# A change to a kernel

A Trainium2 kernel in raw Bass. Each change is traced through the code before it is run; then its result is given, and at the end why.

## The inputs

From the reference program:

~~~python
kernel_name = 'mk_adj_resnorm_d2_adj_512_0deb7c'
_drawn_inputs = setup_inputs
def setup_inputs(seed: int = 0):
    np.random.seed(seed)
    _w = jnp.asarray
    def _rec_inputs():
        import jax
        import jax.numpy as jnp
        _gk = jax.random.key(seed)
        x = -0.0005207 + 1.001 * jax.random.normal(jax.random.fold_in(_gk, 1), (4096, 512), jnp.float32)
        _a = jax.random.bernoulli(jax.random.fold_in(_gk, 2), 0.00195312, (4096, 4096))
        _a = jnp.logical_or(_a, jnp.swapaxes(_a, -1, -2))
        _a = jnp.logical_or(_a, jnp.eye(4096, dtype=bool))
        adj = _a.astype(jnp.int32)
        return x, adj
    x, adj = _rec_inputs()
    def _L0_gnn_setup():
        import jax, jax.numpy as jnp
        import numpy as np
        ALPHA = 0.2
        NEG_FILL = -9000000000000000.0
        key = jax.random.key(seed)
        k1, k2, k3, k4 = jax.random.split(key, 4)
        N, D, H, F = (4096, 512, 8, 64)
        h = jax.random.normal(k1, (N, D), dtype=jnp.float32)
        adj = jax.random.randint(k2, (N, N), 0, 2, dtype=jnp.int32)
        W = jax.random.normal(k3, (H, D, F), dtype=jnp.float32) * (1.0 / np.sqrt(D))
        a = jax.random.normal(k4, (H, 2 * F), dtype=jnp.float32) * 0.1
        return {'h': h, 'adj': adj, 'W': W, 'a': a}
    _L0_gnn_all = _L0_gnn_setup()
    _L0_gnn_in = {k: v for k, v in _L0_gnn_all.items() if k in ('W', 'a', )}
    del _L0_gnn_all
    def _L1_gnn_setup():
        import jax, jax.numpy as jnp
        import numpy as np
        HEAD_SIZE = 8
        QK_DIM = 512
        V_DIM = 512
        N = 4096
        ATT_DIM = QK_DIM // HEAD_SIZE
        SCALE = ATT_DIM ** (-0.5)
        NEG_FILL = jnp.float32(-9000000000000000.0)
        key = jax.random.key(seed)
        k1, k2, k3, k4 = jax.random.split(key, 4)
        x1 = jax.random.normal(k1, (N, QK_DIM), dtype=jnp.float32)
        x2 = jax.random.normal(k2, (N, QK_DIM), dtype=jnp.float32)
        v = jax.random.normal(k3, (N, V_DIM), dtype=jnp.float32)
        adj = jax.random.randint(k4, (N, N), 0, 2, dtype=jnp.int32)
        return {'x1': x1, 'x2': x2, 'v': v, 'adj': adj}
    _L1_gnn_all = _L1_gnn_setup()
    _L1_gnn_in = {k: v for k, v in _L1_gnn_all.items() if k in ('x2', 'v', )}
    del _L1_gnn_all
    return {
        "x": x,
        "adj": adj,
        "L0_gnn_W": _L0_gnn_in["W"],
        "L0_gnn_a": _L0_gnn_in["a"],
        "L1_gnn_x2": _L1_gnn_in["x2"],
        "L1_gnn_v": _L1_gnn_in["v"],
    }
def setup_inputs(seed=0):
    import zlib
    import numpy as np
    out = dict(_drawn_inputs(seed))
    spreads = {}
    factors = {}
    for name, (base, spread) in spreads.items():
        noise = np.random.default_rng([zlib.crc32(name.encode()), seed]).standard_normal(out[name].shape)
        drawn = base * np.exp(spread * noise) if base else spread * noise
        out[name] = jnp.asarray(drawn.astype(out[name].dtype))
    for name, factor in factors.items():
        out[name] = (out[name] * factor).astype(out[name].dtype)
    return out
~~~

## The kernel

This version passes the check below. Parts that the changes do not touch are left out, as marked.

~~~python
from contextlib import ExitStack
import numpy as np
import concourse.bass as bass
from concourse import mybir
P = 128
ALU = mybir.AluOpType
ACT = mybir.ActivationFunctionType
F32 = mybir.dt.float32
F16 = mybir.dt.float16
BF16 = mybir.dt.bfloat16
I32 = mybir.dt.int32
AX_X = mybir.AxisListType.X
RMAX = bass.bass_isa.ReduceOp.max
SLOPE = 0.2
EPS = 1e-5
LOG_GAT_SCALE = float(10 * np.log(2.0))
LOG_ATT_SCALE = float(15 * np.log(2.0))
MASKED = -float(2.0**100)
W_UP = 256.0
LOG_W_UP = float(8 * np.log(2.0))
HALVES = ((0, 0), (1, 0), (0, 1))
def bass_gat_then_masked_attention(
    nc: bass.Bass,
# ... lines 24 to 30 left out
):
    N, D = x.shape
    H, _, F = W.shape
    C = D // P
    NT = N // P
    SUB = 4
    IB = SUB * P
    NB = N // IB
    G = 4
    F1 = F + 1
    UW = 2 * F1
    RING = 4
    GROUPS = NT // 2
    SCALE = float(F) ** -0.5
    assert D == H * F and F == 64 and N % IB == 0 and H % 2 == 0 and NT == 32
    uw_d = nc.dram_tensor("uw_scratch", (H, P, NT, 2 * UW), F16, kind="Internal").ap()
    kT_d = nc.dram_tensor("kT_scratch", (H, P, N), F16, kind="Internal").ap()
    v_d = nc.dram_tensor("v_scratch", (H, P, NT, 2 * F1), F16, kind="Internal").ap()
    src_d = nc.dram_tensor("src_scratch", (H, N), F32, kind="Internal").ap()
# ... lines 50 to 55 left out
    with ExitStack() as whole:
        def sb(stack, name, shape, dt):
            return stack.enter_context(nc.sbuf_tensor(name, shape, dt))
        def ps(stack, name, shape, dt):
            return stack.enter_context(nc.psum_tensor(name, shape, dt))
        def sem(stack, name):
            return stack.enter_context(nc.semaphore(name))
        ident = sb(whole, "ident", [P, P], F32)
        ident16 = sb(whole, "ident16", [P, P], F16)
        identb = sb(whole, "identb", [P, P], BF16)
        maskI = sb(whole, "maskI", [P, P], BF16)
        neg_dst = sb(whole, "neg_dst", [P, NT, H], F32)
        pos_w = sb(whole, "pos_w", [P, NT, H], F32)
        neg_w = sb(whole, "neg_w", [P, NT, H], F32)
        kmax2 = sb(whole, "kmax2", [P, H], F32)
        adjT = sb(whole, "adjT", [P, NT, IB], BF16)
        with ExitStack() as prep:
# ... lines 73 to 92 left out
            fall = sb(prep, "fall", [P, NT, 2, H], F32)
# ... lines 94 to 139 left out
            ph = sem(prep, "ph")
# ... lines 141 to 153 left out
            with nc.Block() as block:
                @block.sync
                def _(sp):
                    for c in range(C):
                        sp.dma_start(
                            Wsb[:, c, :].rearrange("p (h f) -> p h f", h=H),
                            W[:, c * P : (c + 1) * P, :].rearrange("h p f -> p h f"),
                        ).then_inc(w_in, 16)
                    sp.dma_start(
                        abc[:].rearrange("p h k f -> p (h k f)"),
                        a.rearrange("h f -> (h f)").partition_broadcast(P),
                    ).then_inc(w_in, 16)
                    with sp.Fori(0, NT // G) as g:
                        for k in range(G):
                            sp.wait_ge(x_used, g * G + k + 1)
                            sp.dma_start(x_s[:, k, :], x_t[bass.ds(g * G + k, 1)].rearrange("o p d -> p (o d)")).then_inc(x_in[k], 16)
                            sp.wait_ge(k_used, g * G + k + 1)
                            sp.dma_start(k_s[:, k, :], x2_t[bass.ds(g * G + k, 1)].rearrange("o p d -> p (o d)")).then_inc(k_in[k], 16)
                            sp.wait_ge(v_used, g * G + k + 1)
                            sp.dma_start(v_s[:, k, :], v_t[bass.ds(g * G + k, 1)].rearrange("o p d -> p (o d)")).then_inc(v_in[k], 16)
                    sp.wait_ge(v_used, NT + G)
                    with sp.Fori(0, H) as st:
                        sp.wait_ge(m_conv, st + 1)
                        sp.dma_start(adj_i, adj_b[0:1, :, :, bass.ds(st * IB, IB)].rearrange("o p s j -> p (o s) j")).then_inc(m_in, 16)
                @block.gpsimd
                def _(pool):
                    def hold(semaphore, value):
                        pool.wait_ge(semaphore, value)
                        pool.sem_inc(pool_held, 1)
                    nc.gpsimd.memset(ident[:], 0.0).then_inc(ids, 1)
                    nc.gpsimd.memset(vv[:], 0.0).then_inc(v_ones, 1)
                    pool.wait_ge(v_ones, 1)
                    nc.gpsimd.memset(vv[:, :, :, :, F : F + 1], 1.0).then_inc(v_ones, 1)
                    pool.wait_ge(ids, 1)
                    nc.gpsimd.affine_select(
                        out=ident[:], in_=ident[:], compare_op=ALU.not_equal, fill=1.0, base=0,
                        pattern=[[-1, P]], channel_multiplier=1,
                    ).then_inc(ids, 1)
                    pool.wait_ge(ids, 2)
                    nc.gpsimd.tensor_copy(ident16[:], ident[:]).then_inc(ids, 1)
                    nc.gpsimd.tensor_copy(identb[:], ident[:]).then_inc(ids, 1)
                    nc.gpsimd.tensor_scalar(maskI[:], ident[:], MASKED, None, ALU.mult).then_inc(ids, 1)
                    pool.sem_inc(v_used, G)
                    pool.sem_inc(vlo, 2)
                    pool.sem_inc(m_conv, 1)
                    pool.wait_ge(v_ones, 2)
                    with pool.Fori(0, NT // G) as g:
                        for k in range(G):
                            i, half = k // 2, k % 2
                            src = v_s[:, k, :].rearrange("p (h f) -> p h f", h=H)
                            hold(v_in[k], g * 16 + 16)
                            if half == 0:
                                hold(vv_out[i], g * 16)
                            nc.gpsimd.tensor_copy(vv[:, i, :, half, 0:F], src).then_inc(vhi, 1)
                            pool.wait_ge(vhi, g * G + k + 1)
                            nc.gpsimd.tensor_tensor(
                                vv[:, i, :, half, F1 : F1 + F], src, vv[:, i, :, half, 0:F], ALU.subtract
                            ).then_inc(vlo, 1)
                            hold(vlo, g * G + k + 3)
                            pool.sem_inc(v_used, 1)
                            if half == 1:
                                pool.dma_start(
                                    v_d[:, :, bass.ds((g * 2 + i) * 2, 2), :].rearrange("h p t c -> p h t c"), vv[:, i]
                                ).then_inc(vv_out[i], 16)
                    pool.wait_ge(fmax, 2)
                    nc.gpsimd.partition_all_reduce(
                        amx[:].rearrange("p k h -> p (k h)"), mx[:].rearrange("p k h -> p (k h)"), P, RMAX
                    ).then_inc(amax, 1)
                    with pool.Fori(0, H) as st:
                        hold(m_in, st * 16 + 16)
                        hold(m_used, st + 1)
                        nc.gpsimd.tensor_scalar(adj_f[:], adj_i, 0.0, None, ALU.is_gt).then_inc(m_conv, 1)
                    for i in range(2):
                        pool.wait_ge(vv_out[i], 16 * (NT // G))
                @block.vector
                def _(dve):
# ... lines 230 to 253 left out
                    with dve.Fori(0, NT // G) as g:
# ... lines 255 to 274 left out
                        dve.wait_ge(fT_ps, g + 1)
                        nc.vector.tensor_scalar(fT[:, bass.ds(g * 512, 512)], psF[0 : 2 * H, :], 1.0 / W_UP, None, ALU.mult).then_inc(fT_sb, 1)
                    dve.wait_ge(d_ps, 1)
                    nc.vector.tensor_copy(fall[:].rearrange("p t k h -> p t (k h)"), psD[:]).then_inc(d_sb, 1)
                    dve.wait_ge(d_sb, 1)
                    nc.vector.tensor_reduce(mx[:, 0, :], fall[:, :, 1, :].rearrange("p t h -> p h t"), AX_X, ALU.max).then_inc(fmax, 1)
                    nc.vector.tensor_reduce(mx[:, 1, :], kn2[:].rearrange("p t h -> p h t"), AX_X, ALU.max).then_inc(fmax, 1)
                    nc.vector.tensor_scalar(neg_dst[:], fall[:, :, 1, :], -1.0, None, ALU.mult).then_inc(ph, 1)
                    dve.wait_ge(amax, 1)
                    top = amx[:, 0:1, :].to_broadcast([P, NT, H])
                    nc.vector.tensor_tensor(dd[:], fall[:, :, 1, :], top, ALU.subtract).then_inc(ph, 1)
                    nc.vector.tensor_tensor(zz[:], fall[:, :, 0, :], top, ALU.add).then_inc(ph, 1)
                    nc.vector.tensor_copy(kmax2[:], amx[:, 1, :]).then_inc(ph, 1)
                    dve.wait_ge(ph, 5)
                    nc.vector.scalar_tensor_tensor(mm[:], zz[:], SLOPE, zz[:], ALU.mult, ALU.max).then_inc(ph, 1)
                    dve.wait_ge(ph, 6)
                    nc.vector.tensor_tensor(pos_w[:], zz[:], mm[:], ALU.subtract).then_inc(ph, 1)
                    nc.vector.scalar_tensor_tensor(neg_w[:], zz[:], SLOPE, mm[:], ALU.mult, ALU.subtract).then_inc(ph, 1)
# ... lines 293 to 432 left out
        with ExitStack() as main:
# ... lines 434 to 436 left out
            uw = sb(main, "uw", [P, 2, NT, 2 * UW], F16)
            src_bc = sb(main, "src_bc", [P, 2, IB], F32)
            dst_h = sb(main, "dst_h", [P, 2, NT], F32)
            step01 = sb(main, "step01", [P, 2, IB], BF16)
            mpos = sb(main, "mpos", [P, RING, IB], BF16)
            wall = sb(main, "wall", [P, 2, SUB, F1], F32)
            fac = sb(main, "fac", [P, 2, SUB, H], F32)
            rden = sb(main, "rden", [P, SUB], F32)
            elu = sb(main, "elu", [P, SUB, F], F32)
            X = sb(main, "X", [P, SUB, D], F32)
            O = sb(main, "O", [P, SUB, D], F32)
            E = sb(main, "E", [P, 2, 1024], F32)
            qq = sb(main, "qq", [P, SUB, H, 3, F], F16)
            qT = sb(main, "qT", [P, 2, 2, IB], F16)
            phi = sb(main, "phi", [P, 2, 1024], F16)
            plo = sb(main, "plo", [P, 2, 1024], F16)
            t1_ = phi[:].rearrange("p i n -> p (i n)").bitcast(F32)[:, 0 : SUB * F1].rearrange("p (s f) -> p s f", s=SUB)
# ... lines 454 to 480 left out
            adjn_read = sem(main, "adjn_read")
            adjps_ready = sem(main, "adjps_ready")
            adjT_ready = sem(main, "adjT_ready")
# ... lines 484 to 486 left out
            uw_in = [sem(main, f"uw_in{i}") for i in range(2)]
            src_in = [sem(main, f"src_in{i}") for i in range(2)]
            dst_ready = sem(main, "dst_ready")
            signs = sem(main, "signs")
            step_ready = sem(main, "step_ready")
            mask_made = sem(main, "mask_made")
            mask_used = sem(main, "mask_used")
            gat_head = sem(main, "gat_head")
            wall_ready = sem(main, "wall_ready")
            gat_out = sem(main, "gat_out")
            elu_exp = sem(main, "elu_exp")
            gat_chain = sem(main, "gat_chain")
            elu_chain = sem(main, "elu_chain")
# ... lines 500 to 523 left out
            plo_done = sem(main, "plo_done")
            pv_done = sem(main, "pv_done")
            att_head = sem(main, "att_head")
            att_out = sem(main, "att_out")
# ... lines 528 to 530 left out
            out_done = sem(main, "out_done")
# ... lines 532 to 534 left out
            HP = H // 2
            with nc.Block() as block:
                @block.sync
                def _(sp):
                    def gat_loads(b, pair):
                        for i in range(2):
                            h = pair * 2 + i
                            sp.wait_ge(gat_head, b * H + h + 1)
                            sp.dma_start(uw[:, i], uw_d[bass.ds(h, 1)].rearrange("o p t c -> p (o t) c")).then_inc(uw_in[i], 16)
                            sp.dma_start(
                                src_bc[:, i, :], src_d[bass.ds(h, 1), bass.ds(b * IB, IB)].rearrange("o n -> (o n)").partition_broadcast(P)
                            ).then_inc(src_in[i], 16)
                    def att_loads(b, nb):
                        with sp.Fori(0, HP) as hp:
                            for i in range(2):
                                h = hp * 2 + i
                                sp.wait_ge(adj_free, b * H + h + 1)
                                sp.dma_start(
                                    adj_s[:], adj_b[bass.ds(nb, 1), :, :, bass.ds(h * IB, IB)].rearrange("o p s j -> p (o s) j")
                                ).then_inc(adj_in, 16)
                                sp.wait_ge(att_head, b * H + h + 1)
                                sp.dma_start(kT[:, i, :], kT_d[bass.ds(h, 1)].rearrange("o p n -> p (o n)")).then_inc(kT_in[i], 16)
                                sp.dma_start(vs[:, i], v_d[bass.ds(h, 1)].rearrange("o p t c -> p (o t) c")).then_inc(v_in2[i], 16)
                    def store(b):
                        sp.wait_ge(y_ready, b + 1)
                        sp.dma_start(out_b[bass.ds(b, 1)].rearrange("o p s d -> p (o s) d"), O[:]).then_inc(out_done, 16)
                    gat_loads(0, 0)
                    with sp.Fori(0, NB - 1) as b:
                        with sp.Fori(1, HP) as hp:
                            gat_loads(b, hp)
                        att_loads(b, b + 1)
                        gat_loads(b + 1, 0)
                        store(b)
                    with sp.Fori(1, HP) as hp:
                        gat_loads(NB - 1, hp)
                    att_loads(NB - 1, NB - 1)
                    store(NB - 1)
                    sp.wait_ge(out_done, 16 * NB + 16)
                @block.gpsimd
                def _(pool):
                    def hold(semaphore, value):
                        pool.wait_ge(semaphore, value)
                        pool.sem_inc(pool_held2, 1)
                    nc.gpsimd.memset(mhalf[:], -0.5).then_inc(consts, 1)
                    nc.gpsimd.memset(phalf[:], 0.5).then_inc(consts, 1)
                    pool.sem_inc(adj_free, 1)
                    pool.sem_inc(x_free2, 1)
                    def rstd_step(n):
                        hold(var_ready, n + 1)
                        nc.gpsimd.tensor_scalar(rstd[:], mv[:, :, 1], EPS, None, ALU.add).then_inc(var_eps, 1)
                        pool.wait_ge(var_eps, n + 1)
                        nc.gpsimd.tensor_tensor(rstd[:], rstd[:], mhalf[:], ALU.pow).then_inc(rstd_ready, 1)
                    pool.wait_ge(consts, 2)
                    with pool.Fori(0, NB) as b:
                        hold(x_free2, b + 1)
                        pool.dma_start(X[:], x_b[bass.ds(b, 1)].rearrange("o p s d -> p (o s) d")).then_inc(x_in2, 16)
                        hold(x_in2, b * 16 + 16)
                        nc.gpsimd.tensor_scalar(Xf, Xf, -1.0, None, ALU.add).then_inc(x_less1, 1)
                        rstd_step(b * 2)
                        hold(qn_ready, b + 1)
                        nc.gpsimd.partition_all_reduce(qam[:], qm[:], P, RMAX).then_inc(qn_all, 1)
                        hold(qn_all, b + 1)
                        nc.gpsimd.tensor_tensor(qk2[:], qam[:], kmax2[:], ALU.mult).then_inc(qk_ready, 1)
                        hold(qk_ready, b + 1)
                        nc.gpsimd.tensor_tensor(qk2[:], qk2[:], phalf[:], ALU.pow).then_inc(qk_root, 1)
                        with pool.Fori(0, H) as st:
                            done = b * H + st
                            hold(adj_in, done * 16 + 16)
                            hold(adjn_read, done + 1)
                            nc.gpsimd.tensor_scalar(adj_n[:], adj_s[:], 0.0, None, ALU.is_gt).then_inc(adjn_ready, 1)
                            hold(adjn_ready, done + 1)
                            pool.sem_inc(adj_free, 1)
                        rstd_step(b * 2 + 1)
                @block.tensor
                def _(pe):
                    for s_, n_ in ((mask_used, RING), (gat_head, 2), (adjn_read, 1), (att_head, 2), (pv_done, 2)):
                        pe.sem_inc(s_, n_)
                    def adj_half(done, half):
                        if half == 0:
                            pe.wait_ge(adjn_ready, done + 1)
                        pe.wait_ge(adjT_ready, 2 * H + done * 2 + half + 1)
                        for t in range(2):
                            for s in range(SUB):
# ... lines 618 to 659 left out
                    def att_pair(b, pair, last_pair):
                        for i in range(2):
# ... lines 662 to 665 left out
                            for g in range(GROUPS):
# ... lines 667 to 678 left out
                                if g == 8 and not final:
                                    q_step(b, h + 1)
                            pe.wait_ge(pv_done, hb * GROUPS + GROUPS + 2)
                            pe.sem_inc(att_head, 1)
                    with pe.Fori(0, NB) as b:
                        with pe.Fori(0, HP) as hp:
                            for i in range(2):
                                hb = b * H + hp * 2 + i
                                pe.wait_ge(uw_in[i], (b * HP + hp) * 16 + 16)
                                pe.wait_ge(gat_out, hb + 1)
                                for jt in range(NT):
                                    pe.wait_ge(mask_made, hb * NT + jt + 1 + 2 * RING)
                                    for s in range(SUB):
                                        for half in range(2):
                                            last = nc.tensor.matmul(
                                                psU[i][:, s // 2, s % 2, :], mpos[:, jt % RING, s * P : (s + 1) * P],
                                                uw[:, i, jt, half * UW : (half + 1) * UW],
                                                start=(jt == 0 and s % 2 == 0 and half == 0), stop=(jt == NT - 1), skip_group_check=True,
                                            )
                                    last.then_inc(mask_used, 1)
                                    for s in range(SUB):
                                        for half in range(2):
                                            last = nc.tensor.matmul(
                                                psW[i][:, s, :], adjT[:, jt, s * P : (s + 1) * P],
                                                uw[:, i, jt, half * UW + F1 : half * UW + 2 * F1],
                                                start=(jt == 0 and s == 0 and half == 0), stop=(jt == NT - 1), skip_group_check=True,
                                            )
                                last.then_inc(gat_head, 1)
                        pe.wait_ge(q_lo, b + 1)
                        q_step(b, 0)
                        head_ready(b, 0, 0)
# ... lines 710 to 715 left out
                def _(act):
                    for s_, n_ in ((s_free, 2), (qT_ready, 1)):
                        act.sem_inc(s_, n_)
                    def wall_copy(b, h, i):
                        hb = b * H + h
                        act.wait_ge(gat_head, hb + 1 + 2)
                        act.wait_ge(gat_out, hb + 1)
                        act.activation(wall[:, i], psW[i], ACT.Copy).then_inc(wall_ready, 1)
                    def elu_part(b, h):
                        act.wait_ge(gat_out, b * H + h + 1 + 2)
                        act.wait_ge(elu_chain, (b * H + h) * 2 + 2)
                        act.activation(elu[:], O[:, :, bass.ds(h * F, F)], ACT.Exp).then_inc(elu_exp, 1)
                    def gat_steps(b, h, i, pair, after):
                        hb = b * H + h
                        act.wait_ge(dst_ready, hb + 1)
                        act.wait_ge(src_in[i], (b * HP + pair) * 16 + 16)
                        for j in range(NT // RING):
                            n = hb * (NT // RING) + j
                            jt = j * RING + RING - 1
                            act.wait_ge(mask_made, hb * NT + jt + 1)
                            act.activation(step01[:, j % 2, :], src_bc[:, i, :], ACT.Sign, bias=dst_h[:, i, jt : jt + 1], scale=-1.0).then_inc(signs, 1)
                            act.wait_ge(signs, n + 1)
                            act.activation(step01[:, j % 2, :], step01[:, j % 2, :], ACT.Relu, scale=-1.0).then_inc(step_ready, 1)
                            if after and j == 1:
                                wall_copy(b, h - 1, 1 - i)
                            if after and j == 5:
                                elu_part(b, h - 1)
                    def q_copy(b, h, i):
                        act.wait_ge(qps_ready, b * H + h + 1)
                        act.activation(qT[:, i], psQ[:], ACT.Copy).then_inc(qT_ready, 1)
                    def att_pair(b, pair, last_pair):
                        for i in range(2):
                            h = pair * 2 + i
                            hb = b * H + h
                            act.activation(shift_h[:, i, :], shift[:, bass.ds(h, 1)], ACT.Copy).then_inc(shh_ready, 1)
                            act.wait_ge(shh_ready, hb + 1)
                            for g in range(GROUPS):
# ... lines 753 to 756 left out
                                if g % 2 == 1:
                                    act.wait_ge(pv_done, n + 1)
                                    act.activation(phi[:, 1, :], psS[1], ACT.Exp, bias=shift_h[:, i, :]).then_inc(phi_ready, 1)
                                    act.wait_ge(phi_ready, hb * (GROUPS // 2) + g // 2 + 1)
                                else:
                                    act.wait_ge(e_ready, n + 1)
                                act.sem_inc(s_free, 1)
                                if g == 10 and not (last_pair and i == 1):
                                    q_copy(b, h + 1, 1 - i)
                    with act.Fori(0, NB) as b:
                        gat_steps(b, 0, 0, 0, False)
                        with act.Fori(0, HP - 1) as hp:
                            gat_steps(b, hp * 2 + 1, 1, hp, True)
                            gat_steps(b, hp * 2 + 2, 0, hp + 1, True)
                        gat_steps(b, H - 1, 1, HP - 1, True)
                        wall_copy(b, H - 1, 1)
                        elu_part(b, H - 1)
                        for s in range(SUB):
                            act.wait_ge(x1_ready, b * SUB + s + 1)
                            for k in (0, 2):
                                act.activation(qq[:, s, :, k, :], X[:, s, :].rearrange("p (h f) -> p h f", h=H), ACT.Copy, scale=SCALE).then_inc(q_hi, 1)
                        q_copy(b, 0, 0)
                        act.wait_ge(shift_ready, b + 1)
                        with act.Fori(0, HP - 1) as hp:
                            att_pair(b, hp, False)
                        att_pair(b, HP - 1, True)
                @block.vector
                def _(dve):
                    for s_, n_ in ((adjT_ready, 2 * H + 1), (gat_out, 2), (att_out, 2), (plo_done, 2), (out_done, 16), (mask_made, 2 * RING), (elu_chain, 2)):
                        dve.sem_inc(s_, n_)
                    def gat_finish(b, h, i):
                        hb = b * H + h
                        dve.wait_ge(wall_ready, hb + 1)
                        dve.wait_ge(out_done, b * 16 + 16)
                        a_pos = fac[:, 0, :, bass.ds(h, 1)].to_broadcast([P, SUB, F1])
                        a_neg = fac[:, 1, :, bass.ds(h, 1)].to_broadcast([P, SUB, F1])
                        for bank in range(2):
                            rows = slice(2 * bank, 2 * bank + 2)
                            nc.vector.tensor_tensor(t1_[:, rows, :], wall[:, i, rows, :], psU[i][:, bank, :, F1:UW], ALU.subtract).then_inc(gat_chain, 1)
                            nc.vector.tensor_tensor(t2_[:, rows, :], psU[i][:, bank, :, 0:F1], a_pos[:, rows, :], ALU.mult).then_inc(gat_chain, 1)
                        dve.wait_ge(gat_chain, hb * 8 + 4)
                        nc.vector.tensor_tensor(t1_[:], t1_[:], a_neg, ALU.mult).then_inc(gat_chain, 1)
                        dve.wait_ge(gat_chain, hb * 8 + 5)
                        nc.vector.tensor_tensor(t1_[:], t1_[:], t2_[:], ALU.add).then_inc(gat_chain, 1)
                        dve.wait_ge(gat_chain, hb * 8 + 6)
                        nc.vector.reciprocal(rden[:], t1_[:, :, F]).then_inc(gat_chain, 1)
                        dve.wait_ge(gat_chain, hb * 8 + 7)
                        nc.vector.tensor_tensor(
                            O[:, :, bass.ds(h * F, F)], t1_[:, :, 0:F], rden[:].unsqueeze(2).to_broadcast([P, SUB, F]), ALU.mult
                        ).then_inc(gat_chain, 1)
                        dve.wait_ge(gat_chain, hb * 8 + 8)
                        dve.sem_inc(gat_out, 1)
                    def elu_add(b, h):
                        hb = b * H + h
                        at = bass.ds(h * F, F)
                        dve.wait_ge(elu_exp, hb + 1)
                        dve.wait_ge(x_less1, b + 1)
                        nc.vector.scalar_tensor_tensor(elu[:], elu[:], 1.0, X[:, :, at], ALU.min, ALU.add).then_inc(elu_chain, 1)
                        dve.wait_ge(elu_chain, hb * 2 + 1 + 2)
                        nc.vector.scalar_tensor_tensor(X[:, :, at], O[:, :, at], 0.0, elu[:], ALU.max, ALU.add).then_inc(elu_chain, 1)
# ... lines 817 to 832 left out
                            nc.vector.bn_aggr(mv[:, s, :], stats[:, s, :]).then_inc(chain, 1)
                        dve.wait_ge(chain, base + 2 * SUB)
                        dve.sem_inc(var_ready, 1)
                    def gat_masks(b, h, i, pair, hooks):
                        hb = b * H + h
                        nc.vector.tensor_copy(dst_h[:, i, :], neg_dst[:, :, bass.ds(h, 1)].rearrange("p t o -> p (t o)")).then_inc(dst_ready, 1)
                        dve.wait_ge(dst_ready, hb + 1)
                        dve.wait_ge(src_in[i], (b * HP + pair) * 16 + 16)
                        for jt in range(NT):
                            if jt in hooks:
                                hooks[jt]()
                            dve.wait_ge(mask_used, hb * NT + jt + 1)
                            if jt % RING == RING - 1:
                                dve.wait_ge(step_ready, hb * (NT // RING) + jt // RING + 1)
                                nc.vector.tensor_tensor(
                                    mpos[:, jt % RING, :], step01[:, jt // RING % 2, :], adjT[:, jt, :], ALU.mult
                                ).then_inc(mask_made, 1)
                            else:
                                nc.vector.scalar_tensor_tensor(
                                    mpos[:, jt % RING, :], src_bc[:, i, :], dst_h[:, i, jt : jt + 1], adjT[:, jt, :], ALU.is_gt, ALU.mult
                                ).then_inc(mask_made, 1)
                    def finish_hooks(b, h, i):
                        return {12: lambda: gat_finish(b, h, i), 26: lambda: elu_add(b, h)}
                    def first_head(b, hooks):
                        for k, w in ((0, pos_w), (1, neg_w)):
                            nc.vector.tensor_copy(fac[:, k], w[:, bass.ds(b * SUB, SUB), :]).then_inc(fac_ready, 1)
                        dve.wait_ge(fac_ready, b * 2 + 2)
                        dve.wait_ge(adjT_ready, (b + 1) * 2 * H + 1)
                        gat_masks(b, 0, 0, 0, hooks)
                    def att_groups(b, h, i, finish_before):
                        hb = b * H + h
                        for g in range(GROUPS):
# ... lines 865 to 885 left out
                        ).then_inc(nm_ready, 1)
                    def after_first_head(b):
                        with dve.Fori(0, HP - 1) as hp:
                            gat_masks(b, hp * 2 + 1, 1, hp, finish_hooks(b, hp * 2, 0))
                            gat_masks(b, hp * 2 + 2, 0, hp + 1, finish_hooks(b, hp * 2 + 1, 1))
                        gat_masks(b, H - 1, 1, HP - 1, finish_hooks(b, H - 2, 0))
                        not_allowed(0)
                        gat_finish(b, H - 1, 1)
                        elu_add(b, H - 1)
                        dve.wait_ge(elu_chain, (b * H + H) * 2 + 2)
                        norm_stats(X, mid, b * 10)
                        not_allowed(1)
                        dve.wait_ge(rstd_ready, b * 2 + 1)
                        for s in range(SUB):
                            nc.vector.tensor_scalar(
                                X[:, s, :], X[:, s, :], mv[:, s, 0:1], rstd[:, s : s + 1], ALU.subtract, ALU.mult
                            ).then_inc(x1_ready, 1)
                        for s in range(SUB):
                            dve.wait_ge(q_hi, (b * SUB + s) * 2 + 2)
                            last = nc.vector.scalar_tensor_tensor(
                                qq[:, s, :, 1, :], X[:, s, :].rearrange("p (h f) -> p h f", h=H), SCALE, qq[:, s, :, 0, :], ALU.mult, ALU.subtract
                            )
                        last.then_inc(q_lo, 1)
                        nc.vector.tensor_tensor(Ef, Xf, Xf, ALU.mult).then_inc(mid, 1)
                        dve.wait_ge(mid, b * 10 + 9)
                        nc.vector.tensor_reduce(
                            qn2[:].rearrange("p s h -> p (s h)"), Ef.rearrange("p (n f) -> p n f", f=F), AX_X, ALU.add
                        ).then_inc(mid, 1)
                        dve.wait_ge(mid, b * 10 + 10)
                        nc.vector.tensor_reduce(qm[:], qn2[:].rearrange("p s h -> p h s"), AX_X, ALU.max).then_inc(qn_ready, 1)
                        not_allowed(2)
                        dve.wait_ge(qk_root, b + 1)
                        nc.vector.tensor_scalar(shift[:], qk2[:], -SCALE * 1.0001, LOG_ATT_SCALE, ALU.mult, ALU.add).then_inc(shift_ready, 1)
                        not_allowed(3)
                        att_groups(b, 0, 0, False)
                        with dve.Fori(0, HP - 1) as hp:
                            att_groups(b, hp * 2 + 1, 1, True)
                            att_groups(b, hp * 2 + 2, 0, True)
                        att_groups(b, H - 1, 1, True)
                    def last_sum(b):
                        att_finish(b, H - 1, 1)
                        nc.vector.tensor_tensor(Of, Of, Xf, ALU.add).then_inc(last_chain, 1)
                        dve.wait_ge(last_chain, b * 9 + 1)
                        dve.sem_inc(x_free2, 1)
                    def last_stats(b):
                        norm_stats(O, last_chain, b * 9 + 1)
                    def last_scale(b):
                        dve.wait_ge(rstd_ready, b * 2 + 2)
                        for s in range(SUB):
                            last = nc.vector.tensor_scalar(O[:, s, :], O[:, s, :], mv[:, s, 0:1], rstd[:, s : s + 1], ALU.subtract, ALU.mult)
                        last.then_inc(y_ready, 1)
                    first_head(0, {})
                    with dve.Fori(0, NB - 1) as b:
                        after_first_head(b)
                        first_head(b + 1, {4: lambda: last_sum(b), 9: lambda: last_stats(b), 17: lambda: last_scale(b)})
                    after_first_head(NB - 1)
                    last_sum(NB - 1)
                    last_stats(NB - 1)
                    last_scale(NB - 1)
_INS = ["x", "adj", "L0_gnn_W", "L0_gnn_a", "L1_gnn_x2", "L1_gnn_v"]
def kernel(**inputs):
# ... lines 947 to 952 left out
    for name in _INS:
        arr = _np.ascontiguousarray(inputs[name])
        arrays[f"in_{name}_dram"] = arr
        args.append(nc.dram_tensor(f"in_{name}_dram", arr.shape, _mybir.dt.from_np(arr.dtype), kind="ExternalInput").ap())
    shape = tuple(arrays["in_x_dram"].shape)
    args.append(nc.dram_tensor("out_0_dram", shape, _mybir.dt.float32, kind="ExternalOutput").ap())
# ... lines 959 to 962 left out
~~~

## The check

Each version is built for the chip and then run in the instruction-level simulator with its race detector on. The run must end, and the outputs must be finite and agree with the reference within bounds. A version can fail by a data race, a semaphore race, a deadlock, NaN or inf, wrong values, a read of memory that it has not written, or a refusal by the build. The simulator fills memory that was never written with NaN and refuses most reads of bytes that still belong to an earlier tile.

## Change 1, to the kernel above

~~~diff
--- before.py
+++ after.py
@@ -17,6 +17,7 @@
 LOG_ATT_SCALE = float(15 * np.log(2.0))
 MASKED = -float(2.0**100)
 W_UP = 256.0
+STEP_UP = float(2.0**40)
 LOG_W_UP = float(8 * np.log(2.0))
 HALVES = ((0, 0), (1, 0), (0, 1))
 def bass_gat_then_masked_attention(
@@ -39,6 +40,8 @@
     G = 4
     F1 = F + 1
     UW = 2 * F1
+    PAIRS = NT // 2
+    SPLIT = PAIRS - PAIRS // 4
     RING = 4
     GROUPS = NT // 2
     SCALE = float(F) ** -0.5
@@ -64,7 +67,7 @@
         ident16 = sb(whole, "ident16", [P, P], F16)
         identb = sb(whole, "identb", [P, P], BF16)
         maskI = sb(whole, "maskI", [P, P], BF16)
-        neg_dst = sb(whole, "neg_dst", [P, NT, H], F32)
+        dst_up = sb(whole, "dst_up", [P, NT, H], F32)
         pos_w = sb(whole, "pos_w", [P, NT, H], F32)
         neg_w = sb(whole, "neg_w", [P, NT, H], F32)
         kmax2 = sb(whole, "kmax2", [P, H], F32)
@@ -279,7 +282,7 @@
                     dve.wait_ge(d_sb, 1)
                     nc.vector.tensor_reduce(mx[:, 0, :], fall[:, :, 1, :].rearrange("p t h -> p h t"), AX_X, ALU.max).then_inc(fmax, 1)
                     nc.vector.tensor_reduce(mx[:, 1, :], kn2[:].rearrange("p t h -> p h t"), AX_X, ALU.max).then_inc(fmax, 1)
-                    nc.vector.tensor_scalar(neg_dst[:], fall[:, :, 1, :], -1.0, None, ALU.mult).then_inc(ph, 1)
+                    nc.vector.tensor_scalar(dst_up[:], fall[:, :, 1, :], STEP_UP, None, ALU.mult).then_inc(ph, 1)
                     dve.wait_ge(amax, 1)
                     top = amx[:, 0:1, :].to_broadcast([P, NT, H])
                     nc.vector.tensor_tensor(dd[:], fall[:, :, 1, :], top, ALU.subtract).then_inc(ph, 1)
@@ -437,8 +440,6 @@
             uw = sb(main, "uw", [P, 2, NT, 2 * UW], F16)
             src_bc = sb(main, "src_bc", [P, 2, IB], F32)
             dst_h = sb(main, "dst_h", [P, 2, NT], F32)
-            step01 = sb(main, "step01", [P, 2, IB], BF16)
-            mpos = sb(main, "mpos", [P, RING, IB], BF16)
             wall = sb(main, "wall", [P, 2, SUB, F1], F32)
             fac = sb(main, "fac", [P, 2, SUB, H], F32)
             rden = sb(main, "rden", [P, SUB], F32)
@@ -447,6 +448,10 @@
             O = sb(main, "O", [P, SUB, D], F32)
             E = sb(main, "E", [P, 2, 1024], F32)
             qq = sb(main, "qq", [P, SUB, H, 3, F], F16)
+            masks = qq[:].rearrange("p s h k f -> p (s h k f)").bitcast(BF16)
+            mpos = masks[:, 0 : RING * 2 * IB].rearrange("p (r n) -> p r n", r=RING)
+            steps = masks[:, RING * 2 * IB : (RING + 2) * 2 * IB].rearrange("p (r t n) -> p r t n", r=2, t=2)
+            mneg = E[:].rearrange("p a b -> p (a b)").bitcast(BF16)[:, 0 : RING * 2 * IB].rearrange("p (r n) -> p r n", r=RING)
             qT = sb(main, "qT", [P, 2, 2, IB], F16)
             phi = sb(main, "phi", [P, 2, 1024], F16)
             plo = sb(main, "plo", [P, 2, 1024], F16)
@@ -487,9 +492,9 @@
             uw_in = [sem(main, f"uw_in{i}") for i in range(2)]
             src_in = [sem(main, f"src_in{i}") for i in range(2)]
             dst_ready = sem(main, "dst_ready")
-            signs = sem(main, "signs")
             step_ready = sem(main, "step_ready")
-            mask_made = sem(main, "mask_made")
+            mpos_made = sem(main, "mpos_made")
+            mneg_made = sem(main, "mneg_made")
             mask_used = sem(main, "mask_used")
             gat_head = sem(main, "gat_head")
             wall_ready = sem(main, "wall_ready")
@@ -605,6 +610,8 @@
                             hold(adjn_ready, done + 1)
                             pool.sem_inc(adj_free, 1)
                         rstd_step(b * 2 + 1)
+                def neg_count(p):
+                    return p - (p + 3) // 4
                 @block.tensor
                 def _(pe):
                     for s_, n_ in ((mask_used, RING), (gat_head, 2), (adjn_read, 1), (att_head, 2), (pv_done, 2)):
@@ -686,23 +693,33 @@
                                 hb = b * H + hp * 2 + i
                                 pe.wait_ge(uw_in[i], (b * HP + hp) * 16 + 16)
                                 pe.wait_ge(gat_out, hb + 1)
-                                for jt in range(NT):
-                                    pe.wait_ge(mask_made, hb * NT + jt + 1 + 2 * RING)
-                                    for s in range(SUB):
-                                        for half in range(2):
-                                            last = nc.tensor.matmul(
-                                                psU[i][:, s // 2, s % 2, :], mpos[:, jt % RING, s * P : (s + 1) * P],
-                                                uw[:, i, jt, half * UW : (half + 1) * UW],
-                                                start=(jt == 0 and s % 2 == 0 and half == 0), stop=(jt == NT - 1), skip_group_check=True,
-                                            )
-                                    last.then_inc(mask_used, 1)
-                                    for s in range(SUB):
-                                        for half in range(2):
-                                            last = nc.tensor.matmul(
-                                                psW[i][:, s, :], adjT[:, jt, s * P : (s + 1) * P],
-                                                uw[:, i, jt, half * UW + F1 : half * UW + 2 * F1],
-                                                start=(jt == 0 and s == 0 and half == 0), stop=(jt == NT - 1), skip_group_check=True,
-                                            )
+                                for p in range(PAIRS):
+                                    split = p % 4 != 0
+                                    pe.wait_ge(mpos_made, hb * PAIRS + p + 1 + 2)
+                                    for t in range(2):
+                                        for s in range(SUB):
+                                            at = slice(t * IB + s * P, t * IB + (s + 1) * P)
+                                            cols = F1 if split else UW
+                                            for half in range(2):
+                                                last = nc.tensor.matmul(
+                                                    psU[i][:, s // 2, s % 2, 0:cols], mpos[:, p % RING, at],
+                                                    uw[:, i, 2 * p + t, half * UW : half * UW + cols],
+                                                    start=(p == 0 and t == 0 and s % 2 == 0 and half == 0), stop=(p == PAIRS - 1), skip_group_check=True,
+                                                )
+                                    if split:
+                                        pe.wait_ge(mneg_made, hb * SPLIT + neg_count(p) + 1)
+                                    for t in range(2):
+                                        for s in range(SUB):
+                                            at = slice(t * IB + s * P, t * IB + (s + 1) * P)
+                                            rest = mneg[:, p % RING, at] if split else adjT[:, 2 * p + t, s * P : (s + 1) * P]
+                                            for half in range(2):
+                                                last = nc.tensor.matmul(
+                                                    psW[i][:, s, :], rest, uw[:, i, 2 * p + t, half * UW + F1 : half * UW + 2 * F1],
+                                                    start=(p == 0 and t == 0 and s == 0 and half == 0), stop=(p == PAIRS - 1), skip_group_check=True,
+                                                )
+                                    if p < PAIRS - 1:
+                                        last.then_inc(mask_used, 1)
+                                pe.sem_inc(mask_used, 1)
                                 last.then_inc(gat_head, 1)
                         pe.wait_ge(q_lo, b + 1)
                         q_step(b, 0)
@@ -725,21 +742,25 @@
                         act.wait_ge(gat_out, b * H + h + 1 + 2)
                         act.wait_ge(elu_chain, (b * H + h) * 2 + 2)
                         act.activation(elu[:], O[:, :, bass.ds(h * F, F)], ACT.Exp).then_inc(elu_exp, 1)
-                    def gat_steps(b, h, i, pair, after):
+                    def dst_load(b, h, i):
+                        act.activation(dst_h[:, i, :], dst_up[:, :, bass.ds(h, 1)].rearrange("p t o -> p (t o)"), ACT.Copy).then_inc(dst_ready, 1)
+                    def gat_steps(b, h, i, pair, after, last_head=False):
                         hb = b * H + h
                         act.wait_ge(dst_ready, hb + 1)
                         act.wait_ge(src_in[i], (b * HP + pair) * 16 + 16)
-                        for j in range(NT // RING):
-                            n = hb * (NT // RING) + j
-                            jt = j * RING + RING - 1
-                            act.wait_ge(mask_made, hb * NT + jt + 1)
-                            act.activation(step01[:, j % 2, :], src_bc[:, i, :], ACT.Sign, bias=dst_h[:, i, jt : jt + 1], scale=-1.0).then_inc(signs, 1)
-                            act.wait_ge(signs, n + 1)
-                            act.activation(step01[:, j % 2, :], step01[:, j % 2, :], ACT.Relu, scale=-1.0).then_inc(step_ready, 1)
-                            if after and j == 1:
+                        for p in range(PAIRS):
+                            act.wait_ge(mpos_made, hb * PAIRS + p + 1)
+                            for t in range(2):
+                                last = act.activation(
+                                    steps[:, p % 2, t, :], src_bc[:, i, :], ACT.Relu, bias=dst_h[:, i, 2 * p + t : 2 * p + t + 1], scale=STEP_UP
+                                )
+                            last.then_inc(step_ready, 1)
+                            if after and p == 2:
                                 wall_copy(b, h - 1, 1 - i)
-                            if after and j == 5:
+                            if after and p == 9:
                                 elu_part(b, h - 1)
+                            if p == 12 and not last_head:
+                                dst_load(b, h + 1, 1 - i)
                     def q_copy(b, h, i):
                         act.wait_ge(qps_ready, b * H + h + 1)
                         act.activation(qT[:, i], psQ[:], ACT.Copy).then_inc(qT_ready, 1)
@@ -764,11 +785,12 @@
                                 if g == 10 and not (last_pair and i == 1):
                                     q_copy(b, h + 1, 1 - i)
                     with act.Fori(0, NB) as b:
+                        dst_load(b, 0, 0)
                         gat_steps(b, 0, 0, 0, False)
                         with act.Fori(0, HP - 1) as hp:
                             gat_steps(b, hp * 2 + 1, 1, hp, True)
                             gat_steps(b, hp * 2 + 2, 0, hp + 1, True)
-                        gat_steps(b, H - 1, 1, HP - 1, True)
+                        gat_steps(b, H - 1, 1, HP - 1, True, last_head=True)
                         wall_copy(b, H - 1, 1)
                         elu_part(b, H - 1)
                         for s in range(SUB):
@@ -782,7 +804,7 @@
                         att_pair(b, HP - 1, True)
                 @block.vector
                 def _(dve):
-                    for s_, n_ in ((adjT_ready, 2 * H + 1), (gat_out, 2), (att_out, 2), (plo_done, 2), (out_done, 16), (mask_made, 2 * RING), (elu_chain, 2)):
+                    for s_, n_ in ((adjT_ready, 2 * H + 1), (gat_out, 2), (att_out, 2), (plo_done, 2), (out_done, 16), (mpos_made, 2), (elu_chain, 2)):
                         dve.sem_inc(s_, n_)
                     def gat_finish(b, h, i):
                         hb = b * H + h
@@ -833,32 +855,29 @@
                             nc.vector.bn_aggr(mv[:, s, :], stats[:, s, :]).then_inc(chain, 1)
                         dve.wait_ge(chain, base + 2 * SUB)
                         dve.sem_inc(var_ready, 1)
-                    def gat_masks(b, h, i, pair, hooks):
+                    def gat_masks(b, h, hooks):
                         hb = b * H + h
-                        nc.vector.tensor_copy(dst_h[:, i, :], neg_dst[:, :, bass.ds(h, 1)].rearrange("p t o -> p (t o)")).then_inc(dst_ready, 1)
-                        dve.wait_ge(dst_ready, hb + 1)
-                        dve.wait_ge(src_in[i], (b * HP + pair) * 16 + 16)
-                        for jt in range(NT):
-                            if jt in hooks:
-                                hooks[jt]()
-                            dve.wait_ge(mask_used, hb * NT + jt + 1)
-                            if jt % RING == RING - 1:
-                                dve.wait_ge(step_ready, hb * (NT // RING) + jt // RING + 1)
-                                nc.vector.tensor_tensor(
-                                    mpos[:, jt % RING, :], step01[:, jt // RING % 2, :], adjT[:, jt, :], ALU.mult
-                                ).then_inc(mask_made, 1)
-                            else:
-                                nc.vector.scalar_tensor_tensor(
-                                    mpos[:, jt % RING, :], src_bc[:, i, :], dst_h[:, i, jt : jt + 1], adjT[:, jt, :], ALU.is_gt, ALU.mult
-                                ).then_inc(mask_made, 1)
+                        for p in range(PAIRS):
+                            if p in hooks:
+                                hooks[p]()
+                            both = adjT[:, 2 * p : 2 * p + 2, :].rearrange("p t n -> p (t n)")
+                            dve.wait_ge(mask_used, hb * PAIRS + p + 1)
+                            dve.wait_ge(step_ready, hb * PAIRS + p + 1)
+                            nc.vector.tensor_tensor(
+                                mpos[:, p % RING, :], steps[:, p % 2].rearrange("p t n -> p (t n)"), both, ALU.min
+                            ).then_inc(mpos_made, 1)
+                            if p % 4 != 0:
+                                dve.wait_ge(mpos_made, hb * PAIRS + p + 1 + 2)
+                                nc.vector.tensor_tensor(mneg[:, p % RING, :], both, mpos[:, p % RING, :], ALU.subtract).then_inc(mneg_made, 1)
                     def finish_hooks(b, h, i):
-                        return {12: lambda: gat_finish(b, h, i), 26: lambda: elu_add(b, h)}
+                        return {5: lambda: gat_finish(b, h, i), 12: lambda: elu_add(b, h)}
                     def first_head(b, hooks):
                         for k, w in ((0, pos_w), (1, neg_w)):
                             nc.vector.tensor_copy(fac[:, k], w[:, bass.ds(b * SUB, SUB), :]).then_inc(fac_ready, 1)
                         dve.wait_ge(fac_ready, b * 2 + 2)
                         dve.wait_ge(adjT_ready, (b + 1) * 2 * H + 1)
-                        gat_masks(b, 0, 0, 0, hooks)
+                        dve.wait_ge(plo_done, b * H * GROUPS + 2)
+                        gat_masks(b, 0, hooks)
                     def att_groups(b, h, i, finish_before):
                         hb = b * H + h
                         for g in range(GROUPS):
@@ -886,9 +905,9 @@
                         ).then_inc(nm_ready, 1)
                     def after_first_head(b):
                         with dve.Fori(0, HP - 1) as hp:
-                            gat_masks(b, hp * 2 + 1, 1, hp, finish_hooks(b, hp * 2, 0))
-                            gat_masks(b, hp * 2 + 2, 0, hp + 1, finish_hooks(b, hp * 2 + 1, 1))
-                        gat_masks(b, H - 1, 1, HP - 1, finish_hooks(b, H - 2, 0))
+                            gat_masks(b, hp * 2 + 1, finish_hooks(b, hp * 2, 0))
+                            gat_masks(b, hp * 2 + 2, finish_hooks(b, hp * 2 + 1, 1))
+                        gat_masks(b, H - 1, finish_hooks(b, H - 2, 0))
                         not_allowed(0)
                         gat_finish(b, H - 1, 1)
                         elu_add(b, H - 1)
@@ -937,7 +956,7 @@
                     first_head(0, {})
                     with dve.Fori(0, NB - 1) as b:
                         after_first_head(b)
-                        first_head(b + 1, {4: lambda: last_sum(b), 9: lambda: last_stats(b), 17: lambda: last_scale(b)})
+                        first_head(b + 1, {2: lambda: last_sum(b), 4: lambda: last_stats(b), 8: lambda: last_scale(b)})
                     after_first_head(NB - 1)
                     last_sum(NB - 1)
                     last_stats(NB - 1)
~~~

### Trace

1. The diff, in order.
 - Adds `STEP_UP`, `PAIRS = 16`, `SPLIT = 16 - 4 = 12`.
 - `neg_dst` becomes `dst_up`, which holds fall·2^40 instead of −fall.
 - The `step01` and `mpos` tensors go. `mpos` and `steps` become views of `qq`, and `mneg` a view of `E`.
 - `signs` and `mask_made` go. `mpos_made` and `mneg_made` come.
 - PE: works on pairs, splits `psU` columns and `psW` weights, and on pair 15 uses `pe.sem_inc(mask_used, 1)`.
 - ACT: `dst_load` moves here. One Relu per tile replaces Sign and Relu, and the hooks sit at p = 2, 9, 12.
 - DVE: `min` for `mpos`, a subtract for `mneg`, a new wait on `plo_done`, and renumbered hooks.

2. View sizes. `qq` has 4·8·3·64 = 6144 two-byte elements per partition. `mpos` takes 0..4095 and `steps` takes 4096..6143, an exact fit. `E` has 2048 fp32, which is 4096 BF16, and `mneg` needs 4·1024 = 4096. Two SBUF tensors were removed, so space falls.

3. Arithmetic. ACT computes Relu(2^40·src + 2^40·dst), which is positive when src > −dst, as the old `is_gt` asked. The minimum with `adjT` gives 0 or 1 unless |src+dst| is below 2^-40. Magnitudes near 1e13 fit BF16. For split pairs `psW` receives (adj − pos)·W and `psU` only columns 0..F1. For p = 0, 4, 8, 12, `psW` receives adj·W and `psU` columns F1..UW receive pos·W. `gat_finish` subtracts `psU[..., F1:UW]` from `wall`, so the sum is neg·W over all pairs, the same as before.

4. PSUM flags. `start` fires on p = 0, t = 0, s even, half 0, once per `psU` bank, on the first matmul there. p = 0 is unsplit, so every column gets its bits and data. Pair 15 is split, so `stop` never reaches columns F1..UW. The Trainium skill's PSUM page says the last flag has no observable effect on the hardware, and `skip_group_check=True` is set.

5. Counts. `neg_count`: p = 1→0, 2→1, 3→2, 5→3, 15→11, so PE waits for `hb*12 + 1 ... 12`, which matches 12 increments per head. `mpos_made` starts at 2. PE asks `hb*16+p+3`, meaning pair p is made. ACT asks `hb*16+p+1`, meaning pair p−2 is made, which protects two `steps` slots. DVE asks `step_ready >= hb*16+p+1`, with one increment per pair. `dst_ready`: one `dst_load` at block start plus one at p = 12 for h = 0..6 gives 8 per block.

6. `dst_h` slots. `dst_load(b, h+1, 1-i)` overwrites the slot read by head h−1 on the same engine. ACT has meanwhile waited on `mpos_made` well past that head's steps, so those reads are finished. `act.wait_ge(dst_ready, hb + 1)` guards the new values. `dst_up` is written in the prep block, before main.

7. `src_bc`. DVE's `src_in` wait went together with its read, and ACT keeps its own. SP's reload waits on `gat_head`, which PE raises only after masks that depended on those ACT reads.

8. Do masks overwrite live `qq` or `E`? At the start of block b+1, ACT has passed `q_copy` for head 7, hence `qps_ready`, before it writes `steps`, and DVE's `mpos` follows `step_ready`. `q_step` is left out, so the place of that increment is not visible. For `E`, the new wait `plo_done >= (b+1)*8*16 + 2` comes after the start value 2. It needs one increment per group, and `att_groups` is partly left out, so this cannot be checked here. In the other direction, `Ef` and the `q_hi` writes follow `gat_finish` of head 7, which waits `wall_ready`, which follows `gat_head`. PE reads are then over.

9. Do hooks inside `first_head` touch `E`? `last_sum` prints only `Of` and `Xf`, and `norm_stats` has `stats` and `mv` in its printed tail. `att_finish` and the definition of `t2_` are not printed. The counts `b*10 + 9` and `b*9 + 1` fit eight statistics steps and no scratch pass.

10. The `mask_used` ring. Start value is 4. DVE pair n waits for n+1, so n−3 increments, which is pair n−4 complete. For pairs 0..14 the increment is on the last `psW` matmul, so it covers `mpos`, `mneg` and `adjT` reads. For pair 15 it is `pe.sem_inc(mask_used, 1)` with no wait. The Trainium skill's PSUM page says a sequencer-side increment can fire while the matmul is in flight. Question: can DVE overwrite slot 3 too early?

11. The slot 3 rewrite is pair 3 of the next head. DVE also needs `step_ready` for p = 3. ACT issues that step only after `if after and p == 2: wall_copy(b, h - 1, 1 - i)`, which begins with `act.wait_ge(gat_head, hb + 1 + 2)`. `gat_head` sits on pair 15's last matmul. For the first head of a block, ACT ran `wall_copy(b, H - 1, 1)` in the block before. `mneg` slot 3 follows the same DVE order. Slot 3 is ordered by `gat_head`, not by the early count.

12. Can the early count stand in for pairs 12..14? Next head's pair 0 needs 13 increments from this head. PE cannot issue pair 15 before `mpos_made` for it, which implies pairs 0..11 are done. On paper, 12 completions plus the sequencer increment make 13 with pair 12 unfinished. Each pair is 32 matmuls and their weight loads. The TensorE page gives a queue of 64 and in-order completion of matmuls, so when the last matmul of pair 15 has been queued, pair 12 lies 64 matmuls beyond the first of pair 14 and has left the queue. Pair 14 lies one pair back and is nearly through. Increments from one engine therefore arrive in program order in practice. A detector that treats the sequencer increment as unordered with earlier completions could still call this a semaphore race. The printed lines do not settle which it does.

13. Deadlock walk. ACT at p = 2 of head h waits for PE to finish h−1. PE needs masks that DVE made before entering head h, and `gat_out` from h−3. DVE at p = 5 needs `wall_ready`, produced after step 2. ACT at p = 9 needs `gat_out` from that hook, and DVE reaches it with steps 0..4 only. At p = 12 `elu_add` needs `elu_exp` from p = 9. In `first_head`, the hook at p = 2 needs PE's attention end, and masks 0 and 1 need no PE work, because of the start value 4. No cycle appears.

14. Operands. `ALU.min` and `ALU.subtract` run on BF16 in SBUF. The two inputs start at partition 0. DVE's `mneg` reads `mpos` after its own wait `hb * PAIRS + p + 1 + 2`. Relu takes a `[P, 1]` bias. All are legal by the engine pages.

15. Weighing. Views, counts, arithmetic and hooks agree. The riskiest new access is the rewrite of `mpos` slot 3 behind an unwaited `pe.sem_inc`, closed by the `gat_head` wait inside `wall_copy` at p = 2. The leftover risk is a semaphore race on `mask_used`, possible rather than certain, and after that the unseen `plo_done` count. A pass is forecast, with moderate confidence.

Verdict before the run: it passes the check (chance of passing: 60 in 100).

### Result

The version failed with a semaphore race.

~~~text
SemaphoreRace: PE (I-2263) increments semaphore 175:mask_used from 19 to 20 and is not ordered after DVE (I-6676)'s wait for it >= 17, which can be met by PE (I-2148) (incremented it to 17) and also by this update: on hardware the wait may pass after either.
~~~

## Trying a fix

Step 12 found this: the bare `pe.sem_inc(mask_used, 1)` of head 0 is the update from 19 to 20. DVE's wait for >= 17 is pair 0 of the next head and counts up to pair 12's increment, which the sequencer does not await. It must follow PE's completed matmuls.

~~~diff
--- before.py
+++ after.py
@@ -720,6 +720,7 @@
                                     if p < PAIRS - 1:
                                         last.then_inc(mask_used, 1)
+                                last.then_inc(gat_head, 1)
+                                pe.wait_ge(gat_head, hb + 1 + 2)
                                 pe.sem_inc(mask_used, 1)
-                                last.then_inc(gat_head, 1)
                         pe.wait_ge(q_lo, b + 1)
                         q_step(b, 0)
~~~

`gat_head` starts at 2, so `hb + 1 + 2` needs pair 15's last matmul. Matmuls complete in order, so the update to 20 follows those to 5 through 19, and covers slot 3's reads. PE waits only for work already issued, so no deadlock arises, and no count or space changes. The left-out `plo_done`, `q_step` and `t2_` lines could hide a second fault, but the printed order around them looks sound. Chance of passing: 85 in 100.

The patched version passed the check.

The pass confirms the bare increment as the fault. The patched version was not run on a chip. The patch cures the fault, since `pe.sem_inc(mask_used, 1)` now follows pair 15's completion. It gives up an overlap: PE holds back its next matmuls until that completion. A wait on `mask_used` for `hb * PAIRS + PAIRS + 3` before the increment would be another place to mend, not tried.

## Why change 1 failed

The deciding rule is on the Trainium skill's PSUM page: a sequencer increment waits only for dispatch, so with no wait or explicit drain between the matmuls and it, it is no completion signal. Before the change, each `jt` had its `mask_used` increment on its last `psU` matmul, and `gat_head` sat on a later `psW` matmul. By that page a chip is exposed too: an early count admits a write of pair 2's masks while pair 14 still reads slot 2 (not run).

The trace in hindsight. Step 12 closed the case with queue depth and "in practice". A 64-deep queue is no ordering promise, and the printed loop puts only 32 matmuls in a pair; for pair 14 only pair 15's 32 lie between it and the bare increment, so "nearly through" was assumed. Its distance is off too: only pair 13's 32 matmuls lie between the end of pair 12 and the first of pair 14, not 64. The start value, both increment lines and DVE's wait were printed, enough, with the rule that step 10 had cited, to see that nothing orders the bare increment after pair 12.

Step 11 tested only slot 3. The count also runs one early for p = 0, 1 and 2 of the next head in the block, and those come before `wall_copy`, which ACT reaches only after step 2, so `gat_head` did not guard them. Step 15 rests on the same oversight when it names slot 3 the riskiest access.

Step 13 gave a wrong reason: masks 0 and 1 of a later block's first head do need PE work. At hb = 8 the wait is 129, so 125 increments, which the previous block's heads supply. Its conclusion stands.

To carry over. When a change moves one increment of a counted semaphore from a matmul to a bare `sem_inc` on the same engine, check every wait that the early count could satisfy. Queue depth does not order the bare increment after the matmuls before it.
